# A change to a kernel

A Trainium2 kernel in Tile. Each change is traced through the code before it is run; then its result is given, and at the end why.

## The inputs

From the reference program:

~~~python
kernel_name = 'mk_decoder_postln_d1_seqx_r4_93de76'
~~~

The reference program's inputs, by name, type and shape:

~~~text
x: float32 [8, 256, 512]
ctx_2048: float32 [8, 256, 512]
L0_attn_Wq: float32 [512, 512]
L0_attn_Wk: float32 [512, 512]
L0_attn_Wv: float32 [512, 512]
L0_attn_Wo: float32 [512, 512]
L0_attn_Wdown: float32 [32, 32]
L0_attn_Wup: float32 [32, 32]
L0_xattn_decay: float32 [1, 16, 1]
L0_ffn_gate_cp: float32 [8134]
L0_ffn_up_cp: float32 [8134]
L0_ffn_down_cp: float32 [8134]
~~~

## The kernel

This version passes the check below.

~~~python
from contextlib import ExitStack
import numpy as np
import concourse.bass as bass
import concourse.tile as tile
from concourse import mybir
from concourse.masks import make_identity
from concourse._compat import with_exitstack
F32 = mybir.dt.float32
U32 = mybir.dt.uint32
AF = mybir.ActivationFunctionType
ALU = mybir.AluOpType
AX = mybir.AxisListType
PSUM = bass.MemoryType.PSUM
P = 128
B, T, D = 8, 256, 512
NH, DH = 16, 32
NT = B * T
DC = D // P
INTER = 2048
NCTRL = INTER * D * 10 // 1289
EPS = 1e-5
GT = 512
NG = NT // GT
TC = GT // P
ND = 4
NTILE = INTER // P
NSUM = 8
NSEG = 4
ROT = 244
WIN = 11
STEP, SPAN = 8, 129
RAW = 4 * WIN
K2 = 64
CH = 64
BASE = (
    (0, 0, 0, 0),
    (1, 1, 2, 1),
    (3, 3, 4, 4),
    (5, 5, 6, 6),
    (7, 7, 8, 8),
    (9, 9, 10, 9),
    (12, 11, 12, 11),
    (13, 13, 13, 13),
)
ALONE = (1070, 1135, 1477, 2003, 2025, 2047)
F32_MAX = float(np.finfo(np.float32).max)
def ffn_plan():
    n = INTER * D
    t = np.linspace(0.0, NCTRL - 1.0, n, dtype=np.float64)
    step = (NCTRL - 1.0) / (n - 1.0)
    period = (n - 1.0) / (NCTRL - 1.0)
    piece = np.clip(np.floor(t).astype(np.int64), 0, NCTRL - 2)
    first = (-(float(INTER) * np.arange(D))) % period
    first[first == 0] = period
    order = np.roll(np.argsort(first, kind="stable"), -ROT)
    outs, bounds = [], []
    exact = np.full(INTER, -1)
    for d in range(ND):
        rows = order[d * P : (d + 1) * P]
        lead = first[rows[0]]
        at = first[rows] + np.where(first[rows] < lead - 1e-9, period, 0.0)
        wins = []
        for j in range(-1, 18):
            b = np.clip(np.ceil(at + period * j - 1e-9).astype(int), 0, INTER)
            if b.max() > 0 and b.min() < INTER:
                wins.append((b.min(), b.max()))
                exact[b.min() : b.max()] = d
        outs.append(rows)
        bounds.append(wins)
    copies, perm = [], []
    for d in range(ND):
        todo = sorted(int(h) for h in outs[d])
        runs = []
        for r in range(26):
            m = [h for h in todo if h % 26 == r]
            while m:
                c = 1
                while c < len(m) and m[c] == m[0] + 26 * c:
                    c += 1
                runs.append((m[0], c))
                m = m[c:]
        runs.sort(key=lambda x: (x[1], x[0] // 26, x[0]))
        while runs:
            h0, c = runs.pop(0)
            best = []
            for nxt in [x for x in runs if x[1] == c]:
                dr, chain = nxt[0] - h0, [nxt]
                while (h0 + dr * (len(chain) + 1), c) in runs:
                    chain.append((h0 + dr * (len(chain) + 1), c))
                if len(chain) > len(best):
                    best = chain
            for x in best:
                runs.remove(x)
            dr = best[0][0] - h0 if best else 0
            copies.append((len(perm), h0, len(best) + 1, dr, c))
            for a in range(len(best) + 1):
                perm += [h0 + dr * a + 26 * m for m in range(c)]
        outs[d] = np.array(perm[d * P :])
    kg = piece.reshape(INTER, D)
    knots = [np.flatnonzero(np.diff(kg[i])) + 1 for i in range(INTER)]
    lows = [min(max(STEP * t - 1, 0), SPAN - WIN) for t in range(NTILE)]
    lows = [[a + SPAN * s for s in range(4)] for a in lows]
    may = [[t for t in range(NTILE) if all(any(a <= b <= a + WIN for a in lows[t]) for b in k)] for k in knots]
    segs = []
    for wins in bounds:
        edges = [0] + [x for w in wins for x in w] + [INTER]
        segs.append([(edges[2 * s], edges[2 * s + 1]) for s in range(len(wins) + 1)])
    seg_of = [
        np.array([next(s for s, (a, b) in enumerate(segs[d] + [(0, INTER)]) if a <= i < b) for i in range(INTER)])
        for d in range(ND)
    ]
    def covers(u, d):
        return range(BASE[u][d], BASE[u][d] + NSEG - (u == 0))
    def sums_for(i, d):
        if i in ALONE:
            return [0]
        return [u for u in range(NSUM) if all(e == d or seg_of[e][i] in covers(u, e) for e in range(ND))]
    room = P // ND // NSUM
    held = {(t, d, u): [] for t in range(NTILE) for d in range(ND) for u in range(NSUM)}
    choices = [
        [(t, d, u) for t in may[i] for d in ((exact[i],) if exact[i] >= 0 else range(ND)) for u in sums_for(i, d)]
        for i in range(INTER)
    ]
    def place(i, seen):
        for k in choices[i]:
            if k in seen:
                continue
            seen.add(k)
            if len(held[k]) < room:
                held[k].append(i)
                return True
            for other in list(held[k]):
                if any(k2 not in seen for k2 in choices[other]):
                    held[k].remove(other)
                    if place(other, seen):
                        held[k].append(i)
                        return True
                    held[k].append(other)
        return False
    for i in sorted(range(INTER), key=lambda i: len(choices[i])):
        assert place(i, set())
    def nodes(a, b):
        x = np.arange(a, b, dtype=np.float64)
        if b - a <= 4:
            at = np.concatenate([x, np.full(4 - len(x), float(a))])
            return at, np.eye(max(len(x), 1), 4)[: len(x)]
        at = (a + b - 1) / 2.0 - (b - 1 - a) / 2.0 * np.cos(np.pi * (np.arange(4) + 0.5) / 4)
        f = np.ones((len(x), 4))
        for k in range(4):
            for m in range(4):
                if m != k:
                    f[:, k] *= (x - at[m]) / (at[k] - at[m])
        return at, f
    def taps(sample, k):
        f = sample * step - k
        b = np.stack(
            [
                -0.5 * f + f**2 - 0.5 * f**3,
                1.0 - 2.5 * f**2 + 1.5 * f**3,
                0.5 * f + 2.0 * f**2 - 1.5 * f**3,
                -0.5 * f**2 + 0.5 * f**3,
            ]
        )
        return b, np.stack([np.clip(k + a, 0, NCTRL - 1) for a in (-1, 0, 1, 2)])
    parts = [
        np.array([sorted(held[t, d, u])[m] for d in range(ND) for m in range(room) for u in range(NSUM)])
        for t in range(NTILE)
    ]
    up_b = np.zeros((4, P, INTER // 2))
    up_i = np.zeros((4, P, INTER // 2), np.int64)
    mom = np.zeros((P, DC, 2, 64))
    for t in range(NTILE):
        places = [(np.arange(WIN)[:, None] + np.array(lows[t], dtype=np.float64)).reshape(-1)]
        inside = []
        edges = [0] + [x for a in lows[t] for x in (a, min(a + WIN, D))] + [D]
        for s in range(5):
            a, b = edges[2 * s], edges[2 * s + 1]
            inside.append(min(a, D - 1))
            at = np.full(4, float(inside[-1]))
            if b > a:
                at, f = nodes(a, b)
                for c in (s - 1, s):
                    lo, hi = max(a, c * P), min(b, (c + 1) * P)
                    if 0 <= c < DC and lo < hi:
                        mom[lo - c * P : hi - c * P, c, s - c, t :: NTILE] = f[lo - a : hi - a]
                assert a >= (s - 1) * P and b <= (s + 1) * P
            places.append(at)
        places = np.concatenate(places)
        rows = parts[t][None, :]
        within = np.concatenate([np.minimum(places[:RAW], D - 1).astype(int), np.repeat(inside, 4)])[:, None]
        b, i = taps(rows * D + places[:, None], piece[rows * D + within])
        b = b * (places < D)[None, :, None]
        at = slice(t % 2 * K2, (t % 2 + 1) * K2), slice(t // 2 * P, (t // 2 + 1) * P)
        up_b[:, at[0], at[1]], up_i[:, at[0], at[1]] = b, i
    fact = [[nodes(a, b) if b > a else (np.full(4, float(min(a, INTER - 1))), None) for a, b in s] for s in segs]
    dn_b = np.zeros((4, P, (NTILE + ND) * P))
    dn_i = np.zeros((4, P, (NTILE + ND) * P), np.int64)
    sums = np.zeros((P, NTILE, K2))
    alone = {}
    for t in range(NTILE):
        rows = parts[t]
        for d in range(ND):
            q = slice(d * 32, (d + 1) * 32)
            sample = outs[d][None, :] * INTER + rows[q, None]
            dn_b[:, q, t * P : (t + 1) * P], dn_i[:, q, t * P : (t + 1) * P] = taps(sample, piece[sample])
        for p, i in enumerate(rows):
            u = p % NSUM
            r = t % NSUM + NSUM * (p // NSUM)
            for d in range(ND):
                if d == p // 32:
                    continue
                s = seg_of[d][i]
                if i in ALONE:
                    free = [s for s in range(NSEG) if s not in covers(0, d) or segs[d][s][0] == segs[d][s][1]]
                    taken = alone.setdefault(d, [])
                    taken.append(i)
                    x = free[(len(taken) - 1) // 4] * 4 + (len(taken) - 1) % 4
                    sums[r, t // NSUM * NSUM + u, x * ND + d] = 1.0
                else:
                    x = (s - BASE[u][d]) * 4 + np.arange(4)
                    sums[r, t // NSUM * NSUM + u, x * ND + d] = fact[d][s][1][i - segs[d][s][0]]
    for u in range(NSUM):
        for d in range(ND):
            col = slice((NTILE + d) * P, (NTILE + d + 1) * P)
            for s in range(NSEG):
                a, b = segs[d][BASE[u][d] + s]
                at, inner = fact[d][BASE[u][d] + s][0], np.full(4, min(a, INTER - 1))
                if u == 0 and (s not in covers(0, d) or a == b):
                    at, inner = np.zeros(4), np.zeros(4, np.int64)
                    for k in range(min(4, len(alone[d]))):
                        at[k] = inner[k] = alone[d].pop(0)
                r = ((u % 2 * 16 + s * 4 + np.arange(4)) * 4 + u // 2)[:, None]
                c = np.arange(col.start, col.stop)[None, :]
                inner = piece[outs[d][None, :] * INTER + inner[:, None]]
                dn_b[:, r, c], dn_i[:, r, c] = taps(outs[d][None, :] * INTER + at[:, None], inner)
    assert not any(alone.values())
    return lows, mom, up_b, up_i, dn_b, dn_i, sums, copies, perm
def chunked(*parts):
    return np.ascontiguousarray(np.stack([a.reshape(4, P, -1, CH).transpose(2, 1, 0, 3) for a in parts], 2))
def blocks(a):
    o = np.zeros((P, P), np.float32)
    for j in range(0, P, DH):
        o[j : j + DH, j : j + DH] = a
    return o
class Ordered:
    class Engine:
        def __init__(self, tc, engine):
            self.tc, self.engine = tc, engine
        def __getattr__(self, name):
            f = getattr(self.engine, name)
            return lambda *a, **k: self.tc.keep_in_program_order(f(*a, **k))
    def __init__(self, tc):
        for name in ("tensor", "vector", "scalar", "gpsimd", "sync"):
            setattr(self, name, self.Engine(tc, getattr(tc.nc, name)))
@with_exitstack
def decoder_kernel(ctx: ExitStack, tc: tile.TileContext, x, xT, ctxT, wq, wkT, wvT, woT, wdownT, wup, decay, up_taps, down_taps, mom_f, sum_f, out, plan):
    nc = tc.nc
    scale = 1.0 / float(np.sqrt(DH))
    lows, copies = plan
    const = ctx.enter_context(tc.tile_pool(name="const", bufs=1, side="left"))
    small = ctx.enter_context(tc.tile_pool(name="small", bufs=4, side="left"))
    rows = ctx.enter_context(tc.tile_pool(name="rows", bufs=6, side="left"))
    ps_big = ctx.enter_context(tc.tile_pool(name="ps_big", bufs=4, space=PSUM))
    ps_mm = ctx.enter_context(tc.tile_pool(name="ps_mm", bufs=4, space=PSUM))
    ident = const.tile([P, P], F32, name="ident")
    make_identity(nc, ident)
    neghalf = const.tile([P, 4], F32, name="neghalf")
    nc.gpsimd.memset(neghalf, -0.5)
    x2 = const.tile([P, NT // P, D], F32, name="x2")
    wg = const.tile([P, INTER // 2], F32, name="wg")
    wu = const.tile([P, INTER // 2], F32, name="wu")
    wd = const.tile([P, (NTILE + ND) * P], F32, name="wd")
    done = ExitStack()
    last = done.enter_context(tc.tile_pool(name="last", bufs=1, side="right"))
    mid = ExitStack()
    att = mid.enter_context(tc.tile_pool(name="att", bufs=1, side="right"))
    first = ExitStack()
    early = first.enter_context(tc.tile_pool(name="early", bufs=1, side="right"))
    nc = Ordered(tc)
    units, chains = [], []
    def slot():
        for c in list(chains):
            if next(c, c) is c:
                chains.remove(c)
    def fill(n):
        for i in range(n):
            if units:
                next(units[0][1])
                units[0][2] -= 1
                if not units[0][2]:
                    units.pop(0)
            if i % 2:
                slot()
                some_taps()
    def norm_plain(h, s, o):
        nm = small.tile([P, 1], F32, tag="nm", name="nm")
        nc.vector.tensor_scalar(nm, s, -1.0 / D, None, ALU.mult)
        yield
        ss = small.tile([P, 1], F32, tag="ss", name="ss")
        nc.scalar.activation(o, h, AF.Square, bias=nm, accum_out=ss)
        yield
        va = small.tile([P, 1], F32, tag="va", name="va")
        nc.gpsimd.tensor_scalar(va, ss, 1.0 / D, EPS, ALU.mult, ALU.add)
        rs = small.tile([P, 1], F32, tag="rs", name="rs")
        nc.gpsimd.tensor_tensor(rs, va, neghalf[:, 0:1], ALU.pow)
        yield
        nc.vector.tensor_scalar(o, h, nm, rs, ALU.add, ALU.mult)
    def norm_wide(h, s, o):
        nm = small.tile([P, 1], F32, tag="nm", name="nm")
        nc.vector.tensor_scalar(nm, s, -1.0 / D, None, ALU.mult)
        mx = small.tile([P, 1], F32, tag="mx", name="mx")
        nc.vector.tensor_reduce(mx, h, AX.X, ALU.max, apply_absolute_value=True)
        yield
        nc.vector.tensor_scalar(mx, mx, 1.0, None, ALU.max)
        c = small.tile([P, 1], F32, tag="c", name="c")
        nc.vector.reciprocal(c, mx)
        nmc = small.tile([P, 1], F32, tag="nmc", name="nmc")
        nc.vector.tensor_tensor(nmc, nm, c, ALU.mult)
        ce = small.tile([P, 1], F32, tag="ce", name="ce")
        nc.vector.tensor_scalar(ce, c, c, EPS, ALU.mult, ALU.mult)
        t = small.tile([P, 1], F32, tag="t", name="t")
        nc.vector.tensor_scalar(t, mx, 2.0**-70, None, ALU.mult)
        yield
        ss = small.tile([P, 1], F32, tag="ss", name="ss")
        nc.scalar.activation(o, h, AF.Square, bias=nmc, scale=c, accum_out=ss)
        yield
        va = small.tile([P, 1], F32, tag="va", name="va")
        nc.vector.tensor_scalar(va, ss, 1.0 / D, ce, ALU.mult, ALU.add)
        rs = small.tile([P, 1], F32, tag="rs", name="rs")
        nc.gpsimd.tensor_tensor(rs, va, neghalf[:, 0:1], ALU.pow)
        tt = small.tile([P, 1], F32, tag="tt", name="tt")
        nc.vector.tensor_scalar(tt, t, t, ss, ALU.mult, ALU.mult)
        ok = small.tile([P, 1], F32, tag="ok", name="ok")
        nc.vector.tensor_scalar(ok, tt, F32_MAX * 2.0**-140, c, ALU.is_le, ALU.mult)
        yield
        rc = small.tile([P, 1], F32, tag="rc", name="rc")
        nc.vector.tensor_tensor(rc, rs, ok, ALU.mult)
        nc.vector.tensor_scalar(o, h, nm, rc, ALU.add, ALU.mult)
    folded, qkvs, rs, sums, xs, yTs = {}, {}, {}, {}, {}, {}
    def taps():
        todo = [(up_taps, s, (wg, wu)) for s in range(INTER // 2 // CH)]
        todo += [(down_taps, s, (wd,)) for s in range(wd.shape[1] // CH)]
        loaded = []
        for at in range(len(todo) + 1):
            if at < len(todo):
                src, s, ws = todo[at]
                c = att.tile([P, 3, 4, CH], F32, tag="taps", name="taps", bufs=2)
                nc.sync.dma_start(out=c[:, : len(ws) + 1], in_=src[s])
                loaded.append(c)
            if at:
                _, s, ws = todo[at - 1]
                c = loaded.pop(0)
                for j, w in enumerate(ws):
                    c4 = c[:, j + 1]
                    nc.gpsimd.tensor_tensor(c4, c4, c[:, 0], ALU.mult)
                    nc.gpsimd.tensor_tensor(c4[:, 0:2, :], c4[:, 0:2, :], c4[:, 2:4, :], ALU.add)
                    nc.gpsimd.tensor_tensor(w[:, s * CH : (s + 1) * CH], c4[:, 0, :], c4[:, 1, :], ALU.add)
            yield
    def some_taps():
        made[0] += 0.62
        while made[0] >= 1:
            made[0] -= 1
            next(weights, None)
    weights, made = taps(), [0]
    def group_tiles(g):
        pool, tag = (att, "odd") if g % 2 else (early, "even")
        return [pool.tile([P, DC, GT], F32, tag=f"{n}_{tag}", name=f"{n}_g") for n in "qkv"]
    def load_x(g):
        xT_g = early.tile([P, DC, GT], F32, tag="xT", name="xT_g")
        nc.sync.dma_start(out=xT_g, in_=xT[:, g * GT : (g + 1) * GT].rearrange("(c p) t -> p c t", p=P))
        return xT_g
    def evict_qkv(g, name, m, ps):
        o = qkvs[g]["qkv".index(name)][:, m, :]
        if name == "q":
            nc.scalar.mul(o, ps, scale)
        elif name == "k":
            nc.vector.tensor_copy(o, ps)
        else:
            nc.scalar.copy(o, ps)
    def project(g, name, m, xT_g):
        ps = ps_mm.tile([P, GT], F32, tag="mm", name=f"ps_{name}")
        for c in range(DC):
            if name == "v":
                lhsT, rhs = xT_g[:, c, m * P : (m + 1) * P], folded[name][:, c, :]
            else:
                lhsT, rhs = folded[name][:, c, m * P : (m + 1) * P], xT_g[:, c, :]
            nc.tensor.matmul(ps, lhsT=lhsT, rhs=rhs, start=(c == 0), stop=(c == DC - 1))
            if c < DC - 1:
                yield
        evict_qkv(g, name, m, ps)
        yield
    def projections(g, xT_g):
        qkvs[g] = group_tiles(g)
        return [[name, project(g, name, m, xT_g), DC] for name in "qkv" for m in range(DC)]
    def recur(n):
        r = last.tile([P, DC, T], F32, tag="r", name="r", bufs=2)
        nc.sync.dma_start(out=r, in_=ctxT[:, n * T : (n + 1) * T].rearrange("(c p) t -> p c t", p=P))
        rs[n] = r
        yield
        yield
        nc.gpsimd.tensor_tensor(r, r, r, ALU.mult)
        yield
        yield
        for ch in range(DC):
            nc.vector.tensor_tensor_scan(
                r[:, ch, :], dec[:, ch : ch + 1].to_broadcast([P, T]), r[:, ch, :], 0.0, ALU.mult, ALU.add
            )
            yield
    def scores(s):
        g, bb, quad = steps[s]
        qT, kT, _ = qkvs[g]
        t0 = bb * T
        sc = [ps_big.tile([P, 2, T], F32, tag="big", name="sc") for _ in range(4)]
        for qc in range(2):
            for j in range(4):
                at = slice(j * DH, (j + 1) * DH)
                nc.tensor.matmul(
                    sc[j][:, qc, :],
                    lhsT=qT[at, quad, t0 + qc * P : t0 + (qc + 1) * P],
                    rhs=kT[at, quad, t0 : t0 + T],
                    start=True,
                    stop=True,
                )
        return sc
    def exponentials(s, j, sc):
        g, bb, quad = steps[s]
        n = g * 2 + bb
        if n not in sums:
            sums[n] = small.tile([P, 2, NH], F32, tag="sums", name="sums")
        h = quad * 4 + j
        nmax = small.tile([P, 2], F32, tag="nmax", name="nmax")
        nc.vector.tensor_reduce(nmax, sc, AX.X, ALU.max, negate=True)
        e = att.tile([P, 2, T], F32, tag="e", name="e", bufs=6)
        for qc in range(2):
            nc.scalar.activation(
                e[:, qc, :], sc[:, qc, :], AF.Exp, bias=nmax[:, qc : qc + 1], accum_out=sums[n][:, qc, h : h + 1]
            )
        return e
    def transposed(e):
        tr = ps_mm.tile([P, 2, T], F32, tag="mm", name="tr_e")
        for kc in range(2):
            for qc in range(2):
                nc.tensor.transpose(tr[:, kc, qc * P : (qc + 1) * P], e[:, qc, kc * P : (kc + 1) * P], ident)
        return tr
    def evicted(tr, copy):
        eT = att.tile([P, 2, T], F32, tag="eT", name="eT", bufs=4)
        copy(eT, tr)
        return eT
    def weighted(s, eTs, av):
        g, bb, quad = steps[s]
        v_g = qkvs[g][2]
        for kc in range(2):
            for j in range(4):
                h = quad * 4 + j
                nc.tensor.matmul(
                    av[j * DH : (j + 1) * DH, quad % 2, :],
                    lhsT=v_g[:, bb * 2 + kc, h * DH : (h + 1) * DH],
                    rhs=eTs[j][:, kc, :],
                    start=(kc == 0),
                    stop=(kc == 1),
                )
    def load_rows(n):
        xs[n] = []
        for qc in range(2):
            x_t = rows.tile([P, D], F32, tag="row", name="x_t")
            r0 = (n * 2 + qc) * P
            nc.sync.dma_start(out=x_t, in_=x[r0 : r0 + P, :])
            xs[n].append(x_t)
    def output(n, qc):
        ps = ps_mm.tile([P, D], F32, tag="mm", name="ps_o")
        for c in range(DC):
            nc.tensor.matmul(
                ps,
                lhsT=yTs[n][c // 2][:, c % 2, qc * P : (qc + 1) * P],
                rhs=w_o[:, c, :],
                start=(c == 0),
                stop=(c == DC - 1),
            )
            if c < DC - 1:
                yield
        h1 = rows.tile([P, D], F32, tag="row", name="h1")
        s1 = small.tile([P, 1], F32, tag="s1", name="s1")
        nc.vector.scalar_tensor_tensor(h1, ps, 1.0, xs[n][qc], ALU.mult, ALU.add, accum_out=s1)
        chains.append(norms(n, qc, h1, s1))
        yield
    def norms(n, qc, h1, s1):
        x1 = rows.tile([P, D], F32, tag="row", name="x1")
        yield from norm_plain(h1, s1, x1)
        tr = ps_mm.tile([P, D], F32, tag="mm", name="tr_r")
        for c in range(DC):
            nc.tensor.transpose(tr[:, c * P : (c + 1) * P], rs[n][:, c, qc * P : (qc + 1) * P], ident)
        yield
        h2 = rows.tile([P, D], F32, tag="row", name="h2")
        s2 = small.tile([P, 1], F32, tag="s2", name="s2")
        nc.vector.scalar_tensor_tensor(h2, tr, 1.0, x1, ALU.add, ALU.mult, accum_out=s2)
        yield from norm_wide(h2, s2, x2[:, n * 2 + qc, :])
    bd_down = early.tile([P, P], F32, name="bd_down")
    bd_up = early.tile([P, P], F32, name="bd_up")
    dec = const.tile([P, DC], F32, name="dec")
    bd_qk = early.tile([P, P], F32, name="bd_qk")
    bd_vo = early.tile([P, P], F32, name="bd_vo")
    w_q = early.tile([P, DC, D], F32, name="w_q")
    w_k = early.tile([P, DC, D], F32, name="w_k")
    w_v = early.tile([P, DC, D], F32, name="w_v")
    w_o = last.tile([P, DC, D], F32, name="w_o")
    folded.update(q=w_q, k=w_k, v=w_v)
    xT_g = early.tile([P, DC, GT], F32, tag="xT", name="xT_g")
    for c in range(DC):
        nc.sync.dma_start(out=w_k[:, c, :], in_=wkT[c * P : (c + 1) * P, :])
        nc.scalar.dma_start(out=xT_g[:, c, :], in_=xT[c * P : (c + 1) * P, 0:GT])
    nc.scalar.dma_start(out=bd_down, in_=wdownT)
    nc.scalar.dma_start(out=bd_up, in_=wup)
    nc.scalar.dma_start(out=dec, in_=decay)
    raw_q = att.tile([P, DC, D], F32, tag="q_odd", name="raw_q")
    nc.sync.dma_start(out=raw_q, in_=wq.rearrange("(c p) i -> p c i", p=P))
    nc.sync.dma_start(out=w_v, in_=wvT.rearrange("(c p) i -> p c i", p=P))
    raw_o = att.tile([P, DC, D], F32, tag="k_odd", name="raw_o")
    nc.sync.dma_start(out=raw_o, in_=woT.rearrange("(c p) i -> p c i", p=P))
    NQ = NH // 4
    steps = [(g, bb, quad) for g in range(NG) for bb in range(GT // T) for quad in range(NQ)]
    qkvs[0] = group_tiles(0)
    ks = [ps_big.tile([P, GT], F32, tag="big", name="ps_k0") for _ in range(DC)]
    for c in range(DC):
        for m in range(DC):
            nc.tensor.matmul(
                ks[m], lhsT=w_k[:, c, m * P : (m + 1) * P], rhs=xT_g[:, c, :], start=(c == 0), stop=(c == DC - 1)
            )
    ps = ps_mm.tile([P, 2, P], F32, tag="mm", name="ps_bd")
    nc.tensor.matmul(ps[:, 0, :], lhsT=bd_down, rhs=bd_down, start=True, stop=True)
    nc.tensor.matmul(ps[:, 1, :], lhsT=bd_up, rhs=bd_down, start=True, stop=True)
    nc.vector.tensor_copy(bd_qk, ps[:, 0, :])
    nc.scalar.copy(bd_vo, ps[:, 1, :])
    for m in range(DC):
        evict_qkv(0, "k", m, ks[m])
    for m in range(DC):
        ps = ps_mm.tile([P, D], F32, tag="mm", name="ps_wq")
        for o in range(DC):
            nc.tensor.matmul(
                ps[:, o * P : (o + 1) * P], lhsT=raw_q[:, o, m * P : (m + 1) * P], rhs=bd_qk, start=True, stop=True
            )
        (nc.vector.tensor_copy if m % 2 else nc.scalar.copy)(w_q[:, m, :], ps)
    for name in "qv":
        for m in range(DC):
            for _ in project(0, name, m, xT_g):
                pass
    xT_g = load_x(1)
    chains.append(recur(0))
    sc = scores(0)
    es = [exponentials(0, j, sc[j]) for j in range(4)]
    for m in range(DC):
        ps = ps_mm.tile([P, D], F32, tag="mm", name="ps_wo")
        nc.tensor.matmul(ps, lhsT=bd_vo, rhs=raw_o[:, m, :], start=True, stop=True)
        (nc.vector.tensor_copy if m % 2 else nc.scalar.copy)(w_o[:, m, :], ps)
    slot()
    ffn = {}
    def open_inputs():
        pool = ctx.enter_context(tc.tile_pool(name="inputs", bufs=1, side="left"))
        ffn["pool"] = pool
        ffn["mom"] = mid.enter_context(tc.tile_pool(name="mom", bufs=1, side="right"))
        ffn["dram"] = ctx.enter_context(tc.tile_pool(name="dram", bufs=2, space=bass.MemoryType.DRAM))
        ffn["mf"] = pool.tile([P, DC, 2, K2], F32, name="mf")
        nc.sync.dma_start(out=ffn["mf"], in_=mom_f)
    xgs = {}
    def inputs(b):
        pool, mf = ffn["pool"], ffn["mf"]
        xt = pool.tile([P, DC, GT], F32, tag="x2T", name="x2T")
        xd = ffn["dram"].tile([4 * SPAN, GT], F32, tag="xd", name="xd")
        md = ffn["dram"].tile([1, 20 * NTILE, GT], F32, tag="md", name="md")
        xg = pool.tile([P, NTILE // 2, GT], F32, tag="xg", name="xg", bufs=2)
        xgs[b] = xg
        for c in range(DC):
            tr = ps_mm.tile([P, GT], F32, tag="mm", name="tr_x2")
            for t in range(TC):
                nc.tensor.transpose(tr[:, t * P : (t + 1) * P], x2[:, b * TC + t, c * P : (c + 1) * P], ident)
            (nc.vector.tensor_copy if c % 2 else nc.scalar.copy)(xt[:, c, :], tr)
            nc.gpsimd.dma_start(out=xd[c : 4 * (P - 1 - c) + c + 1 : 4, :], in_=xt[c:, c, :])
            if c:
                row = 4 * (SPAN - c) + c - 1
                nc.sync.dma_start(out=xd[row : row + 4 * c - 3 : 4, :], in_=xt[:c, c, :])
            yield
        past = SPAN * ND - D
        nc.sync.dma_start(out=xd[4 * (SPAN - past) + 3 :: 4, :], in_=xt[:past, 0, :])
        for h, odd, n, j0 in ((0, 0, NTILE // 2 - 1, 1), (1, NTILE - 1, NTILE // 2 - 1, 0)):
            for t, m, j in ((odd, 1, odd // 2), (2 * j0 + h, n, j0)):
                step = 4 * (lows[t + 2][0] - lows[t][0]) if m > 1 else 0
                from_ = bass.AP(xd.tensor, xd.offset + 4 * lows[t][0] * GT, [[GT, RAW], [step * GT, m], [1, GT]])
                nc.sync.dma_start(out=xg[h * K2 : h * K2 + RAW, j : j + m, :], in_=from_)
        mo = ffn["mom"].tile([P, ND, GT], F32, tag="fin", name="mom")
        ps = {}
        for c in range(DC):
            for s in (c, c + 1):
                if s // 2 not in ps:
                    ps[s // 2] = ps_mm.tile([P, GT], F32, tag="mm", name="ps_mom")
                at = slice(s % 2 * K2, (s % 2 + 1) * K2)
                nc.tensor.matmul(
                    ps[s // 2][at, :],
                    lhsT=mf[:, c, s - c, :],
                    rhs=xt[:, c, :],
                    start=(s == c + 1 or c == 0),
                    stop=(s == c or c == DC - 1),
                )
            if c == 1:
                nc.vector.tensor_copy(mo[:, 0, :], ps[0])
            if c == DC - 1:
                nc.vector.tensor_copy(mo[:, 1, :], ps[1])
                nc.scalar.copy(mo[:K2, 2, :], ps[2][:K2, :])
                nc.gpsimd.dma_start(out=md[:, : 2 * P].rearrange("h (c p) t -> (h p) c t", p=P), in_=mo[:, :2, :])
                nc.gpsimd.dma_start(out=md[0, 2 * P :], in_=mo[:K2, 2, :])
                for h in range(2):
                    to = h * K2 + RAW
                    from_ = bass.AP(md.tensor, md.offset + h * GT, [[NTILE * GT, 20], [2 * GT, NTILE // 2], [1, GT]])
                    nc.sync.dma_start(out=xg[to : to + 20], in_=from_)
            yield
    pending = None
    for s, (g, bb, quad) in enumerate(steps):
        n = g * 2 + bb
        if quad == 0 and bb == 0:
            if g + 1 < NG:
                units += projections(g + 1, xT_g)
            else:
                first.close()
                open_inputs()
                units += [["i", inputs(0), 2 * DC], ["i", inputs(1), 2 * DC]]
        if quad == 0 and n:
            load_rows(n - 1)
            o = [["o", output(n - 1, qc), DC] for qc in range(2)]
            if bb and g + 1 < NG:
                units[1:1] = o[:1]
                units.append(o[1])
            else:
                units[1:1] = o
            chains.append(recur(n))
        more = s + 1 < len(steps)
        if more and steps[s + 1][0] != g:
            while any(u[0] != "o" for u in units):
                fill(4)
            if g + 2 < NG:
                xT_g = load_x(g + 2)
        if more:
            sc = scores(s + 1)
        after = []
        def ahead(j):
            if more:
                after.append(exponentials(s + 1, j, sc[j]))
        if quad % 2:
            rec = small.tile([P, 2, 8], F32, tag="rec", name="rec")
            nc.vector.reciprocal(rec, sums[n][:, :, quad // 2 * 8 : quad // 2 * 8 + 8])
            wide = att.tile([P, 2, 8, DH], F32, tag="wide", name="wide")
            nc.vector.tensor_copy(wide, rec.unsqueeze(3).to_broadcast([P, 2, 8, DH]))
        tr0 = transposed(es[0])
        ahead(0)
        eTs = [evicted(tr0, nc.vector.tensor_copy)]
        tr1 = transposed(es[1])
        tr2 = transposed(es[2])
        if pending is not None:
            y, av = pending
            nc.vector.tensor_tensor(y, av, y, ALU.mult)
            pending = None
        eTs.append(evicted(tr1, nc.scalar.copy))
        ahead(1)
        eTs.append(evicted(tr2, nc.vector.tensor_copy))
        fill(2)
        tr3 = transposed(es[3])
        ahead(2)
        eTs.append(evicted(tr3, nc.scalar.copy))
        ahead(3)
        fill(6 if g + 1 < NG else 2)
        if quad % 2:
            tr = ps_mm.tile([P, 2, T], F32, tag="mm", name="tr_rec")
            for q in range(2):
                for qc in range(2):
                    nc.tensor.transpose(
                        tr[:, q, qc * P : (qc + 1) * P],
                        wide[:, qc, q * 4 : q * 4 + 4, :].rearrange("p h r -> p (h r)"),
                        ident,
                    )
            y = last.tile([P, 2, T], F32, tag="yT", name="yT", bufs=4)
            nc.scalar.copy(y, tr)
            yTs.setdefault(n, []).append(y)
        else:
            av = ps_mm.tile([P, 2, T], F32, tag="mm", name="av")
        weighted(s, eTs, av)
        if quad % 2:
            pending = y, av
        es = after
    y, av = pending
    nc.vector.tensor_tensor(y, av, y, ALU.mult)
    nc.scalar.activation(neghalf[:, 3:4], neghalf[:, 2:3], AF.Silu)
    for _ in weights:
        pass
    mid.close()
    load_rows(NG * 2 - 1)
    units += [["o", output(NG * 2 - 1, qc), DC] for qc in range(2)]
    work = ctx.enter_context(tc.tile_pool(name="work", bufs=2, side="left"))
    sf = work.tile([P, NTILE, K2], F32, name="sf", bufs=1)
    nc.sync.dma_start(out=sf, in_=sum_f)
    made[0] = -1e9
    inters, ys, sorted_, xps, nats = {}, {}, {}, {}, {}
    def gate_up(b, j):
        pgs, pus = [], []
        for w, pool, tag, to in ((wg, ps_mm, "mm", pgs), (wu, ps_big, "big", pus)):
            for h in range(2):
                at = slice(h * K2, (h + 1) * K2)
                ps = pool.tile([P, GT], F32, tag=tag, name="pg" if w is wg else "pu")
                nc.tensor.matmul(ps, lhsT=w[at, j * P : (j + 1) * P], rhs=xgs[b][at, j, :], start=True, stop=True)
                to.append(ps)
        for h in range(2):
            sg = work.tile([P, GT], F32, tag="sg", name="sg")
            nc.scalar.activation(sg, pgs[h], AF.Silu)
            inter = work.tile([P, GT], F32, tag="inter", name="inter", bufs=NTILE)
            nc.vector.tensor_tensor(inter, pus[h], sg, ALU.mult)
            inters[b, 2 * j + h] = inter
    def gather(b, t):
        g, r = t // NSUM, t % NSUM
        if not r:
            nats[b, g] = work.tile([P, NSUM, GT], F32, tag=f"nat{g}", name="nat", bufs=1)
        nc.sync.dma_start(out=nats[b, g][r::NSUM], in_=inters[b, t])
    def exact(b, t):
        if t == 0:
            ys[b] = [ps_big.tile([P, GT], F32, tag="big", name=f"y{d}") for d in range(ND)]
        for d in range(ND):
            q = slice(d * 32, (d + 1) * 32)
            nc.tensor.matmul(
                ys[b][d], lhsT=wd[q, t * P : (t + 1) * P], rhs=inters[b, t][q, :], start=(t == 0), stop=False
            )
    def into_sums(b, v):
        if v == 0:
            sorted_[b] = late.tile([P, ND, GT], F32, tag="fin", name="fin")
        acc = ps_mm.tile([P, GT], F32, tag="mm", name="ps_s")
        for g in range(NTILE // NSUM):
            for a in range(2):
                u = 2 * v + a
                nc.tensor.matmul(
                    acc[a * K2 : (a + 1) * K2, :],
                    lhsT=sf[:, g * NSUM + u, :],
                    rhs=nats[b, g][:, u, :],
                    start=(g == 0),
                    stop=(g == NTILE // NSUM - 1),
                )
        o = work.tile([P, GT], F32, tag="inter", name="sum", bufs=NTILE)
        (nc.vector.tensor_copy if v % 2 else nc.scalar.copy)(o, acc)
        nc.sync.dma_start(out=sorted_[b][v::ND], in_=o)
    def finish(b):
        y = late.tile([P, ND, GT], F32, tag="ys", name="ys")
        for d in range(ND):
            nc.tensor.matmul(
                ys[b][d],
                lhsT=wd[:, (NTILE + d) * P : (NTILE + d + 1) * P],
                rhs=sorted_[b][:, d, :],
                start=False,
                stop=True,
            )
            (nc.vector.tensor_copy if d % 2 else nc.scalar.copy)(y[:, d, :], ys[b][d])
        ys[b] = y
    def outcome(b, t):
        tr = ps_mm.tile([P, D], F32, tag="mm", name="tr_y")
        for d in range(ND):
            nc.tensor.transpose(tr[:, d * P : (d + 1) * P], ys[b][:, d, t * P : (t + 1) * P], ident)
        yield
        h3 = rows.tile([P, D], F32, tag="row", name="h3")
        s3 = small.tile([P, 1], F32, tag="s3", name="s3")
        nc.vector.scalar_tensor_tensor(h3, tr, 1.0, xps[b][:, t, :], ALU.mult, ALU.add, accum_out=s3)
        o = rows.tile([P, D], F32, tag="row", name="o")
        yield from norm_plain(h3, s3, o)
        r0 = (b * TC + t) * P
        nc.sync.dma_start(out=out[r0 : r0 + P, :], in_=o)
    def residual(b):
        xp = late.tile([P, TC, D], F32, tag="x2p", name="x2p")
        xps[b] = xp
        i = 0
        for at, h0, n, dr, m in copies:
            for a in range(n):
                nc.gpsimd.tensor_copy(
                    xp[:, :, at + a * m : at + (a + 1) * m],
                    x2[:, b * TC : (b + 1) * TC, h0 + dr * a : h0 + dr * a + 26 * (m - 1) + 1 : 26],
                )
                i += 1
                if i % 6 == 0:
                    yield
    def settle():
        while chains:
            slot()
    for b in range(NG):
        for j in range(NTILE // 2):
            gate_up(b, j)
            gather(b, 2 * j)
            gather(b, 2 * j + 1)
            if b:
                slot()
        if b == 0:
            fill(2 * DC)
        if 0 < b < NG - 1:
            units.append(["i", inputs(b + 1), 2 * DC])
        fill(4)
        for t in range(NTILE):
            exact(b, t)
            if b and t in (5, 6, 7, 8):
                chains.append(outcome(b - 1, t - 5))
            slot()
            if b == 0 and t < 5:
                slot()
            if b == 0 and t == 4:
                settle()
                done.close()
                late = ffn["mom"] = ctx.enter_context(tc.tile_pool(name="late", bufs=1, side="right"))
            if t in (2, 3, 4, 5):
                fill(1)
            if t == 9:
                settle()
                chains.append(residual(b))
                for v in range(NSUM // 2):
                    into_sums(b, v)
        assert not units
        finish(b)
    for t in range(TC):
        chains.append(outcome(NG - 1, t))
        slot()
    settle()
    mid.close()
def kernel(
    x,
    ctx_2048,
    L0_attn_Wq,
    L0_attn_Wk,
    L0_attn_Wv,
    L0_attn_Wo,
    L0_attn_Wdown,
    L0_attn_Wup,
    L0_xattn_decay,
    L0_ffn_gate_cp,
    L0_ffn_up_cp,
    L0_ffn_down_cp,
):
    import concourse.bacc as bacc
    from concourse.bass_utils import run_bass_kernel_spmd
    x = np.asarray(x).reshape(NT, D)
    lows, mom, up_b, up_i, dn_b, dn_i, sums, copies, perm = ffn_plan()
    pad = np.zeros((4, P, -dn_b.shape[2] % CH))
    dn_b, dn_i = np.concatenate([dn_b, pad], 2), np.concatenate([dn_i, pad.astype(np.int64)], 2)
    ins = {
        "x": x,
        "xT": x.T,
        "ctxT": np.asarray(ctx_2048).reshape(NT, D).T,
        "wq": L0_attn_Wq,
        "wkT": np.asarray(L0_attn_Wk).T,
        "wvT": np.asarray(L0_attn_Wv).T,
        "woT": np.asarray(L0_attn_Wo).T,
        "wdownT": blocks(np.asarray(L0_attn_Wdown).T),
        "wup": blocks(L0_attn_Wup),
        "decay": np.repeat(np.asarray(L0_xattn_decay).reshape(NH), DH).reshape(DC, P).T,
        "up_taps": chunked(up_b.astype(np.float32), np.asarray(L0_ffn_gate_cp)[up_i], np.asarray(L0_ffn_up_cp)[up_i]),
        "down_taps": chunked(dn_b.astype(np.float32), np.asarray(L0_ffn_down_cp)[dn_i]),
        "mom_f": mom.astype(np.float32),
        "sum_f": sums.astype(np.float32),
    }
    nc = bacc.Bacc("TRN2", target_bir_lowering=False, num_devices=1)
    arrays, args = {}, []
    for name, a in ins.items():
        a = np.ascontiguousarray(a)
        arrays[f"in_{name}"] = a
        args.append(nc.dram_tensor(f"in_{name}", a.shape, mybir.dt.from_np(a.dtype), kind="ExternalInput").ap())
    args.append(nc.dram_tensor("out_0", (NT, D), F32, kind="ExternalOutput").ap())
    with tile.TileContext(nc) as tc:
        decoder_kernel(tc, *args, (lows, copies))
    r = run_bass_kernel_spmd(nc, [arrays], core_ids=[0])
    return r.results[0]["out_0"][:, np.argsort(perm)].reshape(B, T, D)
~~~

## The check

Each version is built for the chip and then run in the instruction-level simulator with its race detector on. The run must end, and the outputs must be finite and agree with the reference within bounds. A version can fail by a data race, a semaphore race, a deadlock, NaN or inf, wrong values, a read of memory that it has not written, or a refusal by the build. The simulator fills memory that was never written with NaN and refuses most reads of bytes that still belong to an earlier tile. Tile gives a tile its slot at its first write; tiles of one tag take their slots in the order in which the code first writes them, while other ready work may be reordered; a deadlock over slots is found when the kernel is built.

## Change 1, to the kernel above

~~~diff
--- before.py
+++ after.py
@@ -292,12 +292,12 @@
             if i % 2:
                 slot()
                 some_taps()
-    def norm_plain(h, s, o):
+    def norm_plain(h, s, o, other=None):
         nm = small.tile([P, 1], F32, tag="nm", name="nm")
         nc.vector.tensor_scalar(nm, s, -1.0 / D, None, ALU.mult)
         yield
         ss = small.tile([P, 1], F32, tag="ss", name="ss")
-        nc.scalar.activation(o, h, AF.Square, bias=nm, accum_out=ss)
+        nc.scalar.activation(o if other is None else other, h, AF.Square, bias=nm, accum_out=ss)
         yield
         va = small.tile([P, 1], F32, tag="va", name="va")
         nc.gpsimd.tensor_scalar(va, ss, 1.0 / D, EPS, ALU.mult, ALU.add)
@@ -516,6 +516,11 @@
     nc.sync.dma_start(out=w_v, in_=wvT.rearrange("(c p) i -> p c i", p=P))
     raw_o = att.tile([P, DC, D], F32, tag="k_odd", name="raw_o")
     nc.sync.dma_start(out=raw_o, in_=woT.rearrange("(c p) i -> p c i", p=P))
+    idle = rows.tile([P, D], F32, tag="row", name="idle")
+    nc.vector.memset(idle, 1.0)
+    ps = ps_mm.tile([P, D], F32, tag="mm", name="ps_idle")
+    for n in (D, D, D // 2):
+        nc.tensor.matmul(ps[:, :n], lhsT=idle[:, :P], rhs=idle[:, :n], start=True, stop=True)
     NQ = NH // 4
     steps = [(g, bb, quad) for g in range(NG) for bb in range(GT // T) for quad in range(NQ)]
     qkvs[0] = group_tiles(0)
@@ -560,7 +565,20 @@
         ffn["dram"] = ctx.enter_context(tc.tile_pool(name="dram", bufs=2, space=bass.MemoryType.DRAM))
         ffn["mf"] = pool.tile([P, DC, 2, K2], F32, name="mf")
         nc.sync.dma_start(out=ffn["mf"], in_=mom_f)
-    xgs = {}
+    xgs, reads = {}, []
+    def windows(xd, xt, xg):
+        past = SPAN * ND - D
+        nc.sync.dma_start(out=xd[4 * (SPAN - past) + 3 :: 4, :], in_=xt[:past, 0, :])
+        for h, odd, n, j0 in ((0, 0, NTILE // 2 - 1, 1), (1, NTILE - 1, NTILE // 2 - 1, 0)):
+            for t, m, j in ((odd, 1, odd // 2), (2 * j0 + h, n, j0)):
+                step = 4 * (lows[t + 2][0] - lows[t][0]) if m > 1 else 0
+                from_ = bass.AP(xd.tensor, xd.offset + 4 * lows[t][0] * GT, [[GT, RAW], [step * GT, m], [1, GT]])
+                nc.sync.dma_start(out=xg[h * K2 : h * K2 + RAW, j : j + m, :], in_=from_)
+    def moments(md, xg):
+        for h in range(2):
+            to = h * K2 + RAW
+            from_ = bass.AP(md.tensor, md.offset + h * GT, [[NTILE * GT, 20], [2 * GT, NTILE // 2], [1, GT]])
+            nc.sync.dma_start(out=xg[to : to + 20], in_=from_)
     def inputs(b):
         pool, mf = ffn["pool"], ffn["mf"]
         xt = pool.tile([P, DC, GT], F32, tag="x2T", name="x2T")
@@ -578,13 +596,10 @@
                 row = 4 * (SPAN - c) + c - 1
                 nc.sync.dma_start(out=xd[row : row + 4 * c - 3 : 4, :], in_=xt[:c, c, :])
             yield
-        past = SPAN * ND - D
-        nc.sync.dma_start(out=xd[4 * (SPAN - past) + 3 :: 4, :], in_=xt[:past, 0, :])
-        for h, odd, n, j0 in ((0, 0, NTILE // 2 - 1, 1), (1, NTILE - 1, NTILE // 2 - 1, 0)):
-            for t, m, j in ((odd, 1, odd // 2), (2 * j0 + h, n, j0)):
-                step = 4 * (lows[t + 2][0] - lows[t][0]) if m > 1 else 0
-                from_ = bass.AP(xd.tensor, xd.offset + 4 * lows[t][0] * GT, [[GT, RAW], [step * GT, m], [1, GT]])
-                nc.sync.dma_start(out=xg[h * K2 : h * K2 + RAW, j : j + m, :], in_=from_)
+        if b > 1:
+            reads.append(lambda: windows(xd, xt, xg))
+        else:
+            windows(xd, xt, xg)
         mo = ffn["mom"].tile([P, ND, GT], F32, tag="fin", name="mom")
         ps = {}
         for c in range(DC):
@@ -606,10 +621,10 @@
                 nc.scalar.copy(mo[:K2, 2, :], ps[2][:K2, :])
                 nc.gpsimd.dma_start(out=md[:, : 2 * P].rearrange("h (c p) t -> (h p) c t", p=P), in_=mo[:, :2, :])
                 nc.gpsimd.dma_start(out=md[0, 2 * P :], in_=mo[:K2, 2, :])
-                for h in range(2):
-                    to = h * K2 + RAW
-                    from_ = bass.AP(md.tensor, md.offset + h * GT, [[NTILE * GT, 20], [2 * GT, NTILE // 2], [1, GT]])
-                    nc.sync.dma_start(out=xg[to : to + 20], in_=from_)
+                if b > 1:
+                    reads.append(lambda: moments(md, xg))
+                else:
+                    moments(md, xg)
             yield
     pending = None
     for s, (g, bb, quad) in enumerate(steps):
@@ -739,7 +754,7 @@
                 )
         o = work.tile([P, GT], F32, tag="inter", name="sum", bufs=NTILE)
         (nc.vector.tensor_copy if v % 2 else nc.scalar.copy)(o, acc)
-        nc.sync.dma_start(out=sorted_[b][v::ND], in_=o)
+        nc.gpsimd.dma_start(out=sorted_[b][v::ND], in_=o)
     def finish(b):
         y = late.tile([P, ND, GT], F32, tag="ys", name="ys")
         for d in range(ND):
@@ -760,10 +775,9 @@
         h3 = rows.tile([P, D], F32, tag="row", name="h3")
         s3 = small.tile([P, 1], F32, tag="s3", name="s3")
         nc.vector.scalar_tensor_tensor(h3, tr, 1.0, xps[b][:, t, :], ALU.mult, ALU.add, accum_out=s3)
-        o = rows.tile([P, D], F32, tag="row", name="o")
-        yield from norm_plain(h3, s3, o)
+        yield from norm_plain(h3, s3, h3, tr)
         r0 = (b * TC + t) * P
-        nc.sync.dma_start(out=out[r0 : r0 + P, :], in_=o)
+        nc.sync.dma_start(out=out[r0 : r0 + P, :], in_=h3)
     def residual(b):
         xp = late.tile([P, TC, D], F32, tag="x2p", name="x2p")
         xps[b] = xp
@@ -781,21 +795,25 @@
         while chains:
             slot()
     for b in range(NG):
+        if 0 < b < NG - 1:
+            units.append(["i", inputs(b + 1), 2 * DC])
+            fill(DC)
         for j in range(NTILE // 2):
             gate_up(b, j)
             gather(b, 2 * j)
             gather(b, 2 * j + 1)
             if b:
                 slot()
+            if b and j == 2:
+                fill(DC)
         if b == 0:
             fill(2 * DC)
-        if 0 < b < NG - 1:
-            units.append(["i", inputs(b + 1), 2 * DC])
-        fill(4)
+        while reads:
+            reads.pop(0)()
         for t in range(NTILE):
             exact(b, t)
-            if b and t in (5, 6, 7, 8):
-                chains.append(outcome(b - 1, t - 5))
+            if b and t == 0:
+                chains += [outcome(b - 1, c) for c in range(TC)]
             slot()
             if b == 0 and t < 5:
                 slot()
@@ -803,18 +821,14 @@
                 settle()
                 done.close()
                 late = ffn["mom"] = ctx.enter_context(tc.tile_pool(name="late", bufs=1, side="right"))
-            if t in (2, 3, 4, 5):
-                fill(1)
-            if t == 9:
+            if t == 7:
                 settle()
                 chains.append(residual(b))
                 for v in range(NSUM // 2):
                     into_sums(b, v)
         assert not units
         finish(b)
-    for t in range(TC):
-        chains.append(outcome(NG - 1, t))
-        slot()
+    chains += [outcome(NG - 1, t) for t in range(TC)]
     settle()
     mid.close()
 def kernel(
~~~

### Trace

1. The diff, hunk by hunk.
- `norm_plain` gains `other`; the Square can go to a second tile.
- `idle` ([P, D], tag "row") and `ps_idle` (tag "mm") are added, with one memset and three matmuls.
- `windows` and `moments` hold the old xd and md reads; for `b > 1` they are queued in `reads`.
- The `into_sums` DMA moves from sync to gpsimd.
- `outcome` drops `o`: Square goes to `tr` (PSUM), the normalised result to `h3`.
- The main loop appends and fills `inputs(b + 1)` earlier, in two `fill(DC)` calls, then runs `reads`. `fill(4)` and the `fill(1)` calls are gone. Four outcomes start at t == 0, and the t == 9 block moves to t == 7.
- The tail appends four outcomes and settles.

2. The idle matmuls. `nc.vector.memset(idle, 1.0)` writes all 512 columns before `idle[:, :P]` and `idle[:, :n]` are read under that name. The output is at most 512 fp32 columns, which is one bank, from SBUF to PSUM, so it is legal. Each matmul has `start=True`, so nothing accumulates. Nobody reads `ps_idle`, so stale bits cannot matter. `idle` takes one of 6 row slots and `ps_idle` one of 4 mm slots, with no later user. The loop name `n` is reassigned by `n = g * 2 + bb`, and the generators take their own `n` as a parameter. No growth in space.

3. Do the units still drain at b == 0, now that `fill(4)` and the `fill(1)` calls are gone? At s = 23 the while loop leaves at most the trailing "o" of 4 steps, and `fill(2)` plus `fill(6)` finish it. At s = 24, `units` is i0 (8), o, o (4 each), i1 (8). Steps 24 to 27 do 4 fills each, 16 in all: i0 and both o. At s = 28 it is i1, o, o, 16 steps, and steps 28 to 31 take 16. Then two `output(7, qc)` units are added, 8 steps, and `fill(2 * DC)` at b == 0 takes all 8. `assert not units` holds. The lost `fill(4)` gave only two `slot()` calls there; `settle()` at t == 4 finishes every norm before `done.close()`.

4. The drain at b == 1 and b == 2. `inputs(b + 1)` has DC yields in each of its two loops, 8 in total. The first `fill(DC)` takes the four transposes, the second at j == 2 takes the four moment steps. The count reaches 0 and the unit is popped. At b == 3 nothing is appended, and the fill only calls `slot()`. x2 rows for inputs(2) are n = 4, 5, and for inputs(3) n = 6, 7; all are written by the settle of b == 0.

5. Does the deferral expose unwritten bytes? `windows(xd, xt, xg)` is queued at the fifth `next`, `moments(md, xg)` at the eighth, so the list runs windows then moments. The lambdas hold that generator's own locals; b = 2 and b = 3 do not mix. The xd writes come in the first half, and `windows` itself issues the last one before its reads. The md writes precede `moments` in program order. Both finish before `gate_up(b + 1)` reads `xgs[b + 1]`: 44 + 20 = 64 rows in each half, as before. xg has `bufs=2`; xg(2) takes the slot of xg(0), whose readers ended in loop 0. `xt` has one slot, but the next `inputs` runs one whole trip later. The reads of xd and md end in the same trip.

6. The single "fin" slot. mo(b+1) is first written at j == 2 of loop b, after `finish(b - 1)` read sorted_[b-1]. Its DMAs to md are issued there, and sorted_[b] is first written at t == 7. The order is mo, then sorted, then finish; no tile waits for a later one. For b == 0, inputs(0) and (1) used the `mom` pool.

7. mm slots during the second fill. ps_mom[0] lives over c = 0, 1; ps[1] from c = 1 to 3; ps[2] at c = 3. The slots run by fill in between advance only residual(b-1), which uses gpsimd and no PSUM. The pg tiles of j = 0 to 2 are already consumed by their Silus. No cycle.

8. Four outcomes at once: do the mm slots suffice? At t = 0 the slot call makes four `tr` tiles, all 4 slots. At t = 1 come h3, s3 and nm; at t = 2 Square writes tr; at t = 3 va and rs; at t = 4 the final scale and the store. `exact` uses ys in ps_big only. The fills at t = 2 to 5 are removed, and `into_sums`, which needs mm, comes at t == 7 after `settle()`. So nothing asks for a fifth mm slot while four are held. In the small pool each of nm, ss and rs needs exactly 4 of 4. The row tag needs 4 of 6. The tail is the same: four outcomes, then settle.

9. Square into PSUM. ScalarE reads h3 in SBUF and writes `tr` as fp32; the Trainium skill's PSUM page allows 4-byte writes by ScalarE. `scalar_tensor_tensor` read `tr` before on VectorE; Tile tracks that write-after-read on the same tile. Two engines on one bank at the same moment would collide, but each `tr` is its own bank, and that dependency separates them. `accum_out=ss` is unaffected. The final `tensor_scalar(o, h, nm, rs, ...)` has o = h = h3, exactly the same elements, so the port split of the two-port mode touches each element after its own read. The DMA then reads h3.

10. Is xps[b-1] complete when outcomes read it? residual(b) starts at t = 8 and gets 8 slot calls to t = 15, then 8 more in gate_up and 4 in the fills. At b = 3 there are only 8, then the tail. Period is 1048575/8133 = 128.928; 26*2048 = 53248 is 413 periods plus 0.57, so each residue class drifts about 11 in 128.9, giving roughly 26 runs plus about 10 crossings, near 36 copies: about 7 calls, within 8. Even one left over would precede the outcomes in `chains`, and they read xps one slot later. x2p has one slot; the outcomes of b-1 end at t == 4, before residual(b).

11. `into_sums` at t == 7. Its sum tiles take four "inter" slots out of 16. exact(b, 0..7) and all gathers are already emitted, so inters 0 to 3 are releasable. `nats` are filled by gathers in gate_up, independent of exact 8 to 15. acc and ys sit in different banks, so the open accumulation in ys keeps its bits.

12. The move to gpsimd. The DMA is SBUF to SBUF, same dtype, no transpose; GpSimd may issue it. Dim 0 of both patterns steps partitions only. The queue waits for the acc copy, which depends on PE and sync gathers already issued, not on the residual copies behind it. `finish` waits for the DMA by Tile's dependency.

13. Weighing: no fault was found. The riskiest new access is the Square into `tr` with all four mm slots held; it is closed by `if t == 7: settle()` standing before `into_sums`, with no mm request between t = 0 and there. The unit count closes with `fill(2 * DC)`. The forecast is a pass.

Verdict before the run: it passes the check (chance of passing: 88 in 100).

### Result

The version passed the check. It also gave the right result on a Trainium2 chip.

## Why change 1 passed

A near version deadlocked:

~~~text
DeadlockException: Deadlock detected!
Tile h3_5822 (needed by I-5824, InstTensorScalarPtr from kernel.py::251) is waiting for a slot of tag 'row' of pool 'rows' (bufs=6); all of that tag's slots are held by h3_5773, h3_5802, h3_5810, o_5776, o_5805, o_5813.
If the tiles on a line above must be live at the same time, raise bufs= for their tag or give some of them another tag.
  line 889, in kernel: with tile.TileContext(nc) as tc:
~~~

From that version to this one (the hunks that bear on the fault; 8 others are left out):

~~~diff
--- before.py
+++ after.py
@@ -293,10 +293,10 @@
                 slot()
                 some_taps()
-    def norm_plain(h, s, o):
+    def norm_plain(h, s, o, other=None):
         nm = small.tile([P, 1], F32, tag="nm", name="nm")
         nc.vector.tensor_scalar(nm, s, -1.0 / D, None, ALU.mult)
         yield
         ss = small.tile([P, 1], F32, tag="ss", name="ss")
-        nc.scalar.activation(o, h, AF.Square, bias=nm, accum_out=ss)
+        nc.scalar.activation(o if other is None else other, h, AF.Square, bias=nm, accum_out=ss)
         yield
         va = small.tile([P, 1], F32, tag="va", name="va")
@@ -753,30 +768,4 @@
             (nc.vector.tensor_copy if d % 2 else nc.scalar.copy)(y[:, d, :], ys[b][d])
         ys[b] = y
-    def last_finish(b):
-        y = late.tile([P, ND, GT], F32, tag="ys", name="ys")
-        acc, ys[b] = ys[b], y
-        chain = [outcome(b, t) for t in range(TC)]
-        def close(d, h):
-            at = slice(h * T, (h + 1) * T)
-            nc.tensor.matmul(
-                acc[d][:, at],
-                lhsT=wd[:, (NTILE + d) * P : (NTILE + d + 1) * P],
-                rhs=sorted_[b][:, d, at],
-                start=False,
-                stop=True,
-            )
-            (nc.vector.tensor_copy if d % 2 else nc.scalar.copy)(y[:, d, at], acc[d][:, at])
-        def on(*ts):
-            for t in ts:
-                next(chain[t], None)
-        for d in range(ND):
-            close(d, 0)
-        close(0, 1)
-        close(1, 1)
-        on(0)
-        close(2, 1)
-        on(0, 1, 0)
-        close(3, 1)
-        on(2, 3, 0, 1, 1, 2, 1, 2, 3, 2, 3, 3, 0, 1, 2, 3)
     def outcome(b, t):
         tr = ps_mm.tile([P, D], F32, tag="mm", name="tr_y")
@@ -787,8 +776,7 @@
         s3 = small.tile([P, 1], F32, tag="s3", name="s3")
         nc.vector.scalar_tensor_tensor(h3, tr, 1.0, xps[b][:, t, :], ALU.mult, ALU.add, accum_out=s3)
-        o = rows.tile([P, D], F32, tag="row", name="o")
-        yield from norm_plain(h3, s3, o)
+        yield from norm_plain(h3, s3, h3, tr)
         r0 = (b * TC + t) * P
-        nc.sync.dma_start(out=out[r0 : r0 + P, :], in_=o)
+        nc.sync.dma_start(out=out[r0 : r0 + P, :], in_=h3)
     def residual(b):
         xp = late.tile([P, TC, D], F32, tag="x2p", name="x2p")
@@ -838,9 +828,7 @@
                     into_sums(b, v)
         assert not units
-        if b == NG - 1:
-            settle()
-            last_finish(b)
-        else:
-            finish(b)
+        finish(b)
+    chains += [outcome(NG - 1, t) for t in range(TC)]
+    settle()
     mid.close()
 def kernel(
~~~

The tight spot is the `row` tag, `bufs=6`, once four `outcome` generators run together. Each one used to hold two row tiles at the same time: `h3`, and `o`, which Square wrote and the final scale overwrote. Here `yield from norm_plain(h3, s3, h3, tr)` sends Square's unused result to the PSUM tile `tr` and normalises `h3` in place, so four outcomes need 4 slots.

The near version kept `o`, and its `last_finish` stepped the chains by `on(0)`, `on(0, 1, 0)` and then `on(2, 3, 0, 1, 1, 2, 1, 2, 3, 2, 3, 3, 0, 1, 2, 3)`. By the time chain 3 came to write its `h3`, chains 0, 1 and 2 each held a pair. These are the three h3 and three o tiles in the message, with h3_5822 as the seventh request. Chain 0's last step, whose scale reads its `h3`, comes later on the same engine, and `keep_in_program_order` forbids moving it ahead, so no slot could come free.

The deciding rule is a slot count: the code gives it and the message confirms it. The same order with `h3` in place would ask for 4 of 6 (not run). PSUM also fits: four `tr` take all four `mm` slots until Square, and no other `mm` tile is asked for before `into_sums` at t == 7.

The trace in hindsight. Step 8 decided it: "The row tag needs 4 of 6" is the count that the near version broke, though step 13 ranked the `mm` slots first.

False in step 10: "4 in the fills" is 2 for `residual(2)`, since at b == 3 the first `fill(DC)` is skipped and only the one at j == 2 gives two `slot()` calls. "413 periods plus 0.57" is 0.55. Neither changes the conclusion, because `residual` needs about 7 calls and still gets at least 8 before the outcomes are appended. Its "near 36 copies" is an estimate.

The result settles the slot doubts of steps 6 to 8 and, with the chip run giving the right result, Square into `tr` and the in-place scale of step 9.

To carry over. When several generators of one kind are interleaved in kept program order, count the tiles of each tag live at every step, and check whether the instruction that frees a slot stands behind the one that waits for it on the same engine.
